# A change to a kernel

A Trainium2 kernel in raw Bass. Each change is traced through the code before it is run; then its result is given, and at the end why.

## The inputs

From the reference program:

~~~python
kernel_name = 'mk_xattn_ffn_d2_seqx_r4_08d087'
~~~

The reference program's inputs, by name, type and shape:

~~~text
x: float32 [8, 112, 256]
ctx_512: float32 [8, 375, 128]
L0_xattn_Wq: float32 [256, 256]
L0_xattn_bq: float32 [256]
L0_xattn_Wk: float32 [128, 256]
L0_xattn_bk: float32 [256]
L0_xattn_Wv: float32 [128, 256]
L0_xattn_bv: float32 [256]
L0_ffn_gate_W: float32 [8, 256]
L0_ffn_W_gate: float32 [8, 1024, 256]
L0_ffn_W_up: float32 [8, 1024, 256]
L0_ffn_W_down: float32 [8, 256, 1024]
L1_xattn_Wq: float32 [256, 256]
L1_xattn_bq: float32 [256]
L1_xattn_Wk: float32 [128, 256]
L1_xattn_bk: float32 [256]
L1_xattn_Wv: float32 [128, 256]
L1_xattn_bv: float32 [256]
L1_xattn_Wo: float32 [256, 256]
L1_xattn_bo: float32 [256]
L1_ffn_w1: float32 [8, 1024, 256]
L1_ffn_w2: float32 [8, 256, 512]
L1_ffn_router_w: float32 [8, 256]
~~~

## The kernel

This version passes the check below. Parts that the changes do not touch are left out, as marked.

~~~python
from contextlib import ExitStack
import concourse.bass as bass
from concourse import mybir
ALU = mybir.AluOpType
ACT = mybir.ActivationFunctionType
F32 = mybir.dt.float32
F16 = mybir.dt.float16
I32 = mybir.dt.int32
U32 = mybir.dt.uint32
AX = mybir.AxisListType
ds = bass.ds
B, T, D = 8, 112, 256
KEYS, C = 375, 128
KC, NKC = 125, 3
KD = D // 128
E = 8
TOPK = 2
HEADS, DK = 16, 16
HP = 4
# ... lines 20 to 25 left out
EW = KD * 2 * FC + (FC // 128) * D
WSCALE = 256.0
# ... lines 28 to 30 left out
SINK_TURNS = (SINK_ITERS - 2) // SINK_SEGS
assert SINK_SEGS * SINK_TURNS + 2 == SINK_ITERS
class Chain:
    def __init__(self, eng, sem):
        self.eng, self.sem, self.base, self.n = eng, sem, 0, 0
    def __call__(self, ins):
        self.n += 1
        ins.then_inc(self.sem, 1)
        self.eng.wait_ge(self.sem, self.base + self.n)
    def enter(self, i, per, start):
        self.base, self.n = start + i * per, 0
    def leave(self, per, trips, start):
        assert self.n == per, (self.n, per)
        self.base, self.n = start + trips * per, 0
# ... lines 45 to 47 left out
class Step:
# ... lines 49 to 51 left out
        return self.i * 4 + (self.k + n)
    @property
    def at(self):
        return self + 0
class Batch:
    def __init__(self, i, k):
# ... lines 58 to 63 stand in the diff
        return b.i * (2 * per) + (b.k * per + n)
    return b * per + n
# ... lines 66 to 72 stand in the diff
    if isinstance(b, Batch) or b in range(1, B):
        first = count(b, len(BOTH), 2 * len(NEXT) - len(BOTH))
    else:
        first = {-1: 0, 0: len(NEXT), B: B * len(BOTH) - len(TAIL)}[b]
    return first + order.index(name)
def norm_count(b, second):
    if second:
        return count(b, 2, 2 * B + 4) if isinstance(b, Batch) or b < B - 2 else 2 * B + b + B + 1
    return count(b, 2, 2 * B - 1) if isinstance(b, Batch) or b > 1 else 2 * B + b + 1
def unit_bank(kind, name):
    return 6 + [kind[h] for h in sorted(kind)].index(name) % 2
def slot3(h):
    return 1 if h == HEADS - 1 else h % 3
def before3(h):
    return {0: -4, 1: -1, 2: -2, HEADS - 1: HEADS - 3}.get(h, h - 3)
def build(nc, a):
    ctx = ExitStack()
    with ctx:
        def sb(name, shape, dt=F32):
            return ctx.enter_context(nc.sbuf_tensor(name, shape, dt))
        sems = {}
        def S(name):
            if name not in sems:
                sems[name] = ctx.enter_context(nc.semaphore(name))
            return sems[name]
        pb = [ctx.enter_context(nc.psum_tensor(f"bank{i}", [128, 512], F32)) for i in range(8)]
# ... lines 99 to 104 stand in the diff
        wlo = sb("wlo", [128, 2, E * EW], F16)
        stage = sb("stage", [128, 2, EW])
        ident = sb("ident", [128, 128])
        ones = sb("ones", [128, 128])
        lower16 = sb("lower16", [T, T], F16)
        ones16 = sb("ones16", [T, T], F16)
        lower = sb("lower", [T, T])
        ctT = sb("ctT", [128, 2, KEYS])
        bq0 = sb("bq0", [128, KD])
# ... lines 114 to 127 stand in the diff
        xnb = sb("xnb", [T, 2, D])
        stats = sb("stats", [T, 2, 6])
        mv = sb("mv", [T, 2, 2])
        vare = sb("vare", [T, 2, 1])
        rstd = sb("rstd", [T, 2, 1])
        carrier = sb("carrier", [T, 4, 1])
# ... lines 134 to 141 left out
        upd = sb("upd", [T, 2, D])
        zT = sb("zT", [C, 2, T])
# ... lines 144 to 146 left out
        msk = sb("msk", [T, B, E], F16)
        m1h = sb("m1h", [T, B, E], F16)
        m2h = sb("m2h", [T, B, E], F16)
# ... lines 150 to 173 left out
        hThi = sb("hThi", [128, 2, FC // 128, 128], F16)
        hTlo = sb("hTlo", [128, 2, FC // 128, 128], F16)
        REGION = 10752
        region = sb("region", [128, REGION])
        XT = TILES * KD * 128
        xThi = region[:, 0:XT // 2].bitcast(F16).rearrange("p (s k n) -> p s k n", k=KD, n=128)
        xTlo = region[:, XT // 2:XT].bitcast(F16).rearrange("p (s k n) -> p s k n", k=KD, n=128)
        yacc = region[:, XT:XT + TILES * D].rearrange("p (s d) -> p s d", d=D)
        yg = whi[0:T, 1, 0:2 * TOPK * B * D].bitcast(F32).rearrange("p (k b d) -> p k b d", k=TOPK, b=B)
        at = [0]
        def carve(p, *dims):
            n = 1
            for v in dims:
                n *= v
            v = region[0:p, at[0]:at[0] + n]
            at[0] += n
            assert at[0] <= REGION, at
            if len(dims) == 1:
                return v
            names = "abcd"[:len(dims)]
            return v.rearrange(f"p ({' '.join(names)}) -> p {' '.join(names)}",
                               **{k: d for k, d in zip(names[1:], dims[1:])})
        def carve16(p, *dims):
            n = 1
            for v in dims:
                n *= v
            v = carve(p, (n + 1) // 2).bitcast(F16)[:, 0:n]
            names = "abcd"[:len(dims)]
            return v.rearrange(f"p ({' '.join(names)}) -> p {' '.join(names)}",
                               **{k: d for k, d in zip(names[1:], dims[1:])})
        NP = 4
        probs = carve(T, NP, KEYS)
        both = at[0]
        probsT = carve(KC, 2, NKC, T)
        ctN = carve(KC, 2, NKC, C)
        wq0T = carve(128, KD, D)
# ... lines 210 to 227 stand in the diff
        def bc(ap, shape):
            return ap.to_broadcast(shape) if hasattr(ap, "to_broadcast") else ap.broadcast(shape)
        block = ctx.enter_context(nc.Block())
        NPH = sum(PHASES)
        def w_src(c0):
# ... lines 233 to 240 left out
        def results(eng, lay):
            eng.wait_ge(S("y_acc"), TILES * sum(PHASES[:lay + 1]))
            eng.dma_start(ys_dram.rearrange("(s p) d -> p s d", p=SLOTS), yacc).then_inc(S("ys_out"), 16)
        @block.sync
        def _(sp):
# ... lines 246 to 259 stand in the diff
                    sp.dma_start(ctN[:, u, :, :], a["ctxN"][:, ds(i * 2 + u, 1), :, :].rearrange(
                        "p o j c -> p (o j) c")).then_inc(S(f"ctx_in{u}"), 16)
            def chunk_in(c, v, wait):
                if wait is not None:
                    sp.wait_ge(S("w_hi"), wait * 2)
                    sp.wait_ge(S("w_lo"), wait * 2)
                sp.dma_start(stage[:, v, :], a["wst"][:, ds(c, 1), :].rearrange("p o n -> p (o n)")
                             ).then_inc(S(f"w_in{v}"), 16)
            for u in range(2):
                ctx_in(0, 0, u, None)
            for v in range(2):
                chunk_in(v, v, None)
            with sp.Fori(1, 4) as i:
                for u in range(2):
                    ctx_in(0, i, u, i * 2 - 1 + u)
                for v in range(2):
                    chunk_in(i * 2 + v, v, i * 2 + v - 1)
            for u in range(2):
                sp.wait_ge(S("z_ps"), B)
                ctx_in(1, 0, u, None)
            rows_in(sp, 0)
            with sp.Fori(E // 2, (PHASES[0] + 1) * E // 2) as i:
# ... lines 282 to 290 stand in the diff
                    chunk_in(i * 2 + v, v, i * 2 + v - 1)
            results(sp, 1)
            for b in range(0, B, 2):
                sp.wait_ge(S("x_done"), b + 2)
                sp.dma_start(a["out"][b:b + 2].rearrange("b t d -> t b d"), x[:, b:b + 2, :]
                             ).then_inc(S("out_done"), 16)
            sp.wait_ge(S("out_done"), 16 * B // 2)
        @block.gpsimd
        def _(pool):
# ... lines 300 to 305 left out
            pool.memset(ones[:], 1.0).then_inc(S("const"), 1)
# ... lines 307 to 318 left out
            zeros = whi[:, 1, 0:2 * TILES * D].bitcast(F32)
            g(pool.memset(zeros, 0.0))
            pool.dma_start(xg_dram.rearrange("(s p) d -> p s d", p=SLOTS),
                           zeros.rearrange("p (s d) -> p s d", d=D)).then_inc(S("zeroed"), 16)
# ... lines 323 to 326 left out
            def widen(n):
                pool.wait_ge(S("rc_ready"), n)
                pool.tensor_tensor(rce[:].rearrange("p (h d) -> p h d", h=HEADS),
                                   rc1[:].unsqueeze(2).to_broadcast([T, HEADS, 2 * DK]),
                                   ones[0:T, 0:2 * DK].unsqueeze(1).to_broadcast([T, HEADS, 2 * DK]),
                                   ALU.mult).then_inc(S("rc_wide"), 1)
            def gather(b):
                for k in range(TOPK):
                    pool.indirect_dma_start(
# ... lines 336 to 358 stand in the diff
                        for half in range(2):
                            for u in range(2):
                                root(i * 4 + (half * 2 + u + 1), u)
                else:
                    gather(0)
                    gather(1)
# ... lines 365 to 385 stand in the diff
                pool.wait_ge(S("slots_ready"), lay + 1)
                pool.wait_ge(S("zeroed"), 16)
                pool.wait_ge(S("xn_kept"), B * (lay + 1) + 1)
                for k in range(TOPK):
                    for b in range(B):
# ... lines 391 to 397 left out
        def pipeline(A, Bf, Cf, extra=None, eng=None):
            def step(s, par):
                A(s, par, None)
                Bf(Step(s.i, s.k - 1) if isinstance(s, Step) else s - 1, 1 - par)
                Cf(Step(s.i, s.k - 2) if isinstance(s, Step) else s - 2, par)
# ... lines 403 to 407 left out
            with eng.Fori(0, 4) as i:
# ... lines 409 to 411 left out
                        extra(i, q // 2, q % 2)
            step(TILES - 1, 0)
            last = TILES - 1
            Bf(last, last % 2)
            Cf(last - 1, (last - 1) % 2)
# ... lines 417 to 423 stand in the diff
            for k in range(KD):
                for e in range(KD):
                    pe.matmul(f[:, k * C:(k + 1) * C], wq0T[:, e, k * 128:(k + 1) * 128], wk0T[:, e, :],
                              start=(e == 0), stop=(e == KD - 1))
            for e in range(KD):
                pe.matmul(f[:, 2 * C:2 * C + 1], wk0T[:, e, :], bq0[:, e:e + 1], start=(e == 0), stop=(e == 1))
            for k in range(KD):
                for e in range(KD):
                    pe.matmul(f[:, 2 * C + 1 + k:2 * C + 2 + k], wq0T[:, e, k * 128:(k + 1) * 128],
                              bk0[:, e:e + 1], start=(e == 0), stop=(e == 1))
            for e in range(KD):
                last = pe.matmul(f[:, 2 * C + 3:2 * C + 4], bq0[:, e:e + 1].to_broadcast([128, 128]),
                                 bk0[:, e:e + 1], start=(e == 0), stop=(e == 1))
            for m in range(HP):
                last = pe.matmul(pb[6][0:T, 0:D], bv1[:, m:m + 1].to_broadcast([128, T]), wo1[:, m, :],
# ... lines 439 to 441 left out
            def turn(lay, i, half):
                for u in range(2):
                    n = i * 4 + half * 2 + u + 1 + lay * 2 * B
# ... lines 445 to 449 left out
            def route(lay, i):
                for u in range(2):
                    pe.wait_ge(S("xnT_sb"), i * 4 + 2 + u + 1 + lay * 2 * B)
                    for k in range(KD):
                        last = pe.matmul(pb[4 + u][0:T, 256:256 + E], xnT[:, u, k, :], router[:, lay, k, :],
                                         start=(k == 0), stop=(k == 1))
                    last.then_inc(S("logit_ps"), 1)
            with pe.Fori(0, 4) as i:
# ... lines 458 to 468 left out
                for u in range(2):
                    n = i * 2 + u + 1
                    pe.wait_ge(S("a_sb"), n)
                    pe.wait_ge(S(f"ctx_in{u}"), i * 32 + 32)
# ... lines 473 to 523 left out
            def experts(lay):
# ... lines 525 to 538 left out
                for p in range(PHASES[lay]):
# ... lines 540 to 558 left out
                    def st_at(st, s, k):
                        if isinstance(s, int):
                            return st[:, s, k, :]
                        return st[:, ds(s.at, 1), k, :].rearrange("p o n -> p (o n)")
                    def turn_h(s, par):
                        pe.wait_ge(S("h_ready"), s + (G + 1))
                        if G or not isinstance(s, int) or s >= 2:
# ... lines 566 to 570 left out
                    def down(s, par):
                        off = pe.snap(expert_at(s), min_val=0, max_val=(E - 1) * EW)
                        pe.wait_ge(S("hT_lo"), s + (G + 1))
                        if G or not isinstance(s, int) or s >= 2:
                            pe.wait_ge(S("y_acc"), s + (G - 1))
                        n = 0
                        for k in range(FC // 128):
                            for st, mvg in ((hThi, whi), (hThi, wlo), (hTlo, whi)):
                                last = pe.matmul(pb[4 + par][:, 0:D], st[:, par, k, :],
                                                 mvg[:, w, ds(off + KD * 2 * FC + k * D, D)],
# ... lines 581 to 585 left out
            experts(0)
            def taken(name, of):
                if name in ("xnT1", "xnT2"):
                    pe.wait_ge(S("xnT_sb"), norm_count(of, int(name == "xnT2")))
                elif name == "q":
                    pe.wait_ge(S("q_in"), count(of, 1, 1))
# ... lines 592 to 598 stand in the diff
                    pe.wait_ge(S("wo_used"), count(of, 1, 1))
                else:
                    pe.wait_ge(S("la_ready"), count(of, 1, B + 1))
            def unit(b, kind, name, of):
                w = pb[unit_bank(kind, name)]
                u = parity(of)
                order = [kind[h] for h in sorted(kind)]
                before = order.index(name) - 2
# ... lines 607 to 613 stand in the diff
                    half = int(name == "xnT2")
                    pe.wait_ge(S("ln_ready"), norm_count(of, half))
                    for k in range(KD):
                        last = pe.transpose(w[:, k * T:(k + 1) * T], xnb[:, half, k * 128:(k + 1) * 128],
# ... lines 618 to 636 stand in the diff
                    pe.wait_ge(S("rc_wide"), count(of, 1, 1))
                    for m in range(HP):
                        last = pe.transpose(w[:, m * T:(m + 1) * T], rce[:, m * 128:(m + 1) * 128],
                                            ident[0:T, 0:T])
                elif name == "wo":
                    pe.wait_ge(S("cat_ready"), count(of, 1, 1))
                    for m in range(HP):
                        last = pe.matmul(w[0:T, 0:D], catT[:, m * T:(m + 1) * T], wo1[:, m, :],
                                         start=(m == 0), stop=(m == HP - 1))
                else:
                    pe.wait_ge(S("xnT_sb"), norm_count(of, 1))
                    for k in range(KD):
                        last = pe.matmul(w[0:T, 0:E], xnT[:, 1, k, :], router[:, 1, k, :],
# ... lines 650 to 667 stand in the diff
                    pe.wait_ge(S("eT_lo"), count(b, HEADS, h - 1))
                for j in range(NKC):
                    last = pe.transpose(pb[3 + h % 2][0:KC, j * T:(j + 1) * T],
                                        probs[:, h % NP, j * KC:(j + 1) * KC], ident[0:T, 0:T])
                last.then_inc(S("eT_ps"), 1)
            def values(b, h):
                u = parity(b)
                pe.wait_ge(S("eT_lo"), count(b, HEADS, h + 1))
                if h == 0:
                    pe.wait_ge(S("v_sb"), count(b, 2, 2))
                    if isinstance(b, Batch) or b > 0:
                        pe.wait_ge(S("cat_ready"), count(b, 1, 0))
                r = 32 * (h % HP)
                to = pb[5][r:r + 2 * DK, (h // HP) * T:(h // HP + 1) * T]
                for n, half in enumerate((eThi, eTlo)):
                    for j in range(NKC):
                        last = pe.matmul(to, v1h[:, u * NKC + j, h, :, :].rearrange("p a d -> p (a d)"),
                                         half[:, slot3(h), j * T:(j + 1) * T],
                                         start=(n == 0 and j == 0), stop=(n == 1 and j == NKC - 1))
                last.then_inc(S("av_ps"), 1)
            def heads(b, kind, first=False, final=False):
                for h in range(HEADS):
                    if h + 2 < HEADS:
                        scores(b, h + 2)
                    elif not final:
                        scores(b + 1, h + 2 - HEADS)
# ... lines 694 to 696 left out
                    elif not first:
                        values(b + -1, HEADS + h - 2)
                    if h in kind:
                        unit(b, kind, kind[h], b + 1 if kind[h] in NEXT.values() else b + -1)
            pe.wait_ge(S("ln_ready"), norm_count(0, 0))
            for name in NEXT.values():
                unit(-1, NEXT, name, 0)
            scores(0, 0)
            scores(0, 1)
            heads(0, NEXT, first=True)
# ... lines 707 to 717 left out
        def _(act):
# ... lines 719 to 732 left out
            with act.Fori(0, 4) as i:
                xnT_out(0, i, 0)
                for u in range(2):
                    act.wait_ge(S("a_ps"), i * 2 + u + 1)
                    nc.scalar.activation(aT[:, u, :], pb[6 + u][:, 0:T], ACT.Identity,
                                         bias=fold[:, 2 * C:2 * C + 1]).then_inc(S("a_sb"), 1)
# ... lines 739 to 774 left out
            def experts(lay):
# ... lines 776 to 780 left out
                for p in range(PHASES[lay]):
# ... lines 782 to 791 left out
                    def hT_high(s, par):
                        act.wait_ge(S("hT_ps"), s + (G + 1))
                        if G or not isinstance(s, int) or s >= 2:
# ... lines 795 to 797 left out
                    def split(i, v, half):
                        w_hi(((ph + 1) % 2, i * 2 + v), v, i + (ph + 1) * (E // 2), half)
                    pipeline(silu, hT_high, lambda s, par: None, split if ph + 1 < NPH else None, act)
# ... lines 801 to 803 left out
            def unit(b, kind, name, of):
                n = unit_count(b, kind, name)
                u, w = parity(of), pb[unit_bank(kind, name)]
# ... lines 807 to 809 left out
                if name in ("xnT1", "xnT2"):
                    half = int(name == "xnT2")
                    nc.scalar.copy(xnT[:, half, :, :].rearrange("p k t -> p (k t)"), w[:, 0:KD * T]
                                   ).then_inc(S("xnT_sb"), 1)
                    if half:
                        nc.scalar.copy(xn_of(of), xnb[:, 1, :]).then_inc(S("xn_kept"), 1)
                elif name in ("v0", "v1"):
                    for j in ((0, 1), (2,))[int(name == "v1")]:
                        last = nc.scalar.copy(v1h[:, u * NKC + j, :, 0, :],
                                              w[0:KC, (j % 2) * D:(j % 2) * D + D].rearrange(
                                                  "p (h d) -> p h d", d=DK))
                    last.then_inc(S("v_hi"), 1)
# ... lines 822 to 828 stand in the diff
                    nc.scalar.copy(rcT[:], w[:, 0:HP * T]).then_inc(S("rcT_sb"), 1)
            def xn_of(b):
                if isinstance(b, Batch):
                    return xn[:, ds(b.i * 2 + b.k, 1), :].rearrange("p o d -> p (o d)")
                return xn[:, b, :]
            def exponent(b, h):
                act.wait_ge(S("nb1_ready"), count(b, HEADS, h + 1))
                nc.scalar.activation(probs[:, h % NP, :], pb[slot3(h)][0:T, 0:KEYS], ACT.Exp,
                                     bias=nb1[:, h:h + 1], accum_out=rs1[:, parity(b), h:h + 1]
                                     ).then_inc(S("e_ready"), 1)
            def eT_high(b, h):
                act.wait_ge(S("eT_ps"), count(b, HEADS, h + 1))
                if isinstance(b, Batch) or b > 0 or h >= 3:
                    act.wait_ge(S("av_ps"), count(b, HEADS, before3(h) + 1))
                nc.scalar.copy(eThi[:, slot3(h), :], pb[3 + h % 2][0:KC, 0:NKC * T]).then_inc(S("eT_hi"), 1)
            def heads(b, kind, first=False, final=False):
                for h in range(HEADS):
                    if h + 1 < HEADS:
# ... lines 847 to 849 left out
                    if h - 1 in kind:
                        unit(b, kind, kind[h - 1], b + 1 if kind[h - 1] in NEXT.values() else b + -1)
                    eT_high(b, h)
            for name in NEXT.values():
                unit(-1, NEXT, name, 0)
            exponent(0, 0)
            heads(0, NEXT, first=True)
            with act.Fori(0, (B - 2) // 2) as i:
                heads(Batch(i, 1), BOTH)
                heads(Batch(i, 2), BOTH)
# ... lines 860 to 863 left out
            experts(1)
        @block.vector
        def _(dve):
            ch = Chain(dve, S("dve_step"))
            dve.wait_ge(S("fold_ps"), 1)
# ... lines 869 to 875 stand in the diff
            ch(nc.vector.tensor_copy(ones16[:], ones[0:T, 0:T]))
            def carry(u):
                nc.vector.memset(carrier[:, u, :], 0.0)
            ch(nc.vector.scalar_tensor_tensor(bo1[:], pb[6][0:T, 0:D], 0.5, bo1[:], ALU.mult, ALU.add))
            ch(nc.vector.tensor_scalar(bq1s[:], bq1[:], DK ** -0.5, None, ALU.mult))
            def xb(i, u):
                return x[:, ds(i * 2 + u, 1), :].rearrange("p o d -> p (o d)")
            def norm(lay, i, half):
                for u in range(2):
                    n = i * 4 + half * 2 + u + 1 + lay * 2 * B
# ... lines 886 to 889 left out
                    nc.vector.tensor_scalar(vare[:, u, :], mv[:, u, 1:2], EPS, None, ALU.add
                                            ).then_inc(S("var_ready"), 1)
                for u in range(2):
                    n = i * 4 + half * 2 + u + 1 + lay * 2 * B
                    dve.wait_ge(S("rstd_ready"), n)
                    if half == 0:
                        kept = i * 2 + lay * B + 1
                        dve.wait_ge(S("xn_kept"), kept)
                    nc.vector.tensor_scalar(xnb[:, u, :], xb(i, u), mv[:, u, 0:1], rstd[:, u, :],
                                            ALU.subtract, ALU.mult).then_inc(S("ln_ready"), 1)
            def logits(lay, i):
                for u in range(2):
                    dve.wait_ge(S("logit_ps"), i * 2 + u + 1 + lay * B)
                    nc.vector.tensor_scalar(la[:, ds(i * 2 + u, 1), :].rearrange("p o e -> p (o e)"),
                                            pb[4 + u][0:T, 256:256 + E], -1.0 / SINK_EPS if lay == 0 else 1.0,
                                            None, ALU.mult).then_inc(S("la_ready"), 1)
            def w_lo(w, e, chunk, v, m, half):
                at = ds(e * EW + half * (EW // 2), EW // 2)
                dve.wait_ge(S(f"w_in{v}"), m * 16 + 16)
                dve.wait_ge(S("w_hi"), chunk * 2 + (1 + half))
                nc.vector.scalar_tensor_tensor(wlo[:, w, at], stage[:, v, half * (EW // 2):(half + 1) * (EW // 2)],
                                               WSCALE, whi[:, w, at], ALU.mult, ALU.subtract
                                               ).then_inc(S("w_lo"), 1)
            per = 2 * (2 * 2) + 2 * 2 + 2 * 2
            start = ch.now
            with dve.Fori(0, 4) as i:
                ch.enter(i, per, start)
                norm(0, i, 0)
                for u in range(2):
                    n = i * 2 + u + 1
                    dve.wait_ge(S("a_ps"), n)
                    nc.vector.tensor_scalar(qbk[:, u, :], pb[2 + u][0:T, 400:401], fold[0:T, 2 * C + 3:2 * C + 4],
                                            None, ALU.add).then_inc(S("qbk_ready"), 1)
# ... lines 923 to 938 left out
                for u in range(2):
# ... lines 940 to 944 left out
                    nc.vector.tensor_tensor(xb(i, u), xb(i, u), upd[:, u, :], ALU.add).then_inc(S("x_upd"), 1)
# ... lines 946 to 956 left out
            def routing(lay):
                a_in, a_out = S("act_in"), S("act_out")
                if lay == 0:
                    ch(nc.vector.tensor_reduce(rr[:], la[:], AX.X, ALU.max))
                    nc.vector.tensor_tensor(la[:], la[:], over_e(rr), ALU.subtract).then_inc(a_in, 1)
                    dve.wait_ge(a_out, 1)
                    nc.vector.tensor_reduce(rr[:], pi[:], AX.X, ALU.add).then_inc(a_in, 1)
# ... lines 964 to 973 left out
                    nc.vector.tensor_tensor(la[:], la[:], over_b(cl[:]), ALU.subtract).then_inc(a_in, 1)
# ... lines 975 to 980 left out
                    nc.vector.tensor_tensor(la[:], la[:], over_b(cc[:]), ALU.subtract).then_inc(a_in, 1)
# ... lines 982 to 993 left out
                    start, per = ch.now, 5 * SINK_TURNS + 2
                    with dve.Fori(0, SINK_SEGS) as j:
# ... lines 996 to 1001 left out
                        nc.vector.tensor_tensor(la[:], la[:], over_b(tmp[:, 0, :]), ALU.add).then_inc(a_in, 1)
# ... lines 1003 to 1005 left out
                else:
                    ch(nc.vector.tensor_reduce(rr[:], la[:], AX.X, ALU.max))
                    nc.vector.tensor_tensor(la[:], la[:], over_e(rr), ALU.subtract).then_inc(a_in, 1)
# ... lines 1009 to 1025 left out
                nc.vector.tensor_tensor(msk[:], m1h[:], m2h[:], ALU.add).then_inc(S("mask_ready"), 1)
# ... lines 1027 to 1042 left out
                for k, hot in enumerate((m1h, m2h)):
                    ch(nc.vector.tensor_tensor(tmp[:], slotv[:], hot[:], ALU.mult))
                    ch(nc.vector.tensor_reduce(sf[:], tmp[:], AX.X, ALU.add))
                    ins = nc.vector.tensor_copy(slot[:, k, :], sf[:])
                    if k == 0:
                        ch(ins)
                ins.then_inc(S("slots_ready"), 1)
            def experts(lay):
# ... lines 1051 to 1057 left out
                for p in range(PHASES[lay]):
# ... lines 1059 to 1075 left out
                    def add(s, par):
                        dve.wait_ge(S("y_ps"), s + (G + 1))
                        to = yacc[:, s, :] if isinstance(s, int) else yacc[:, ds(s.at, 1), :].rearrange("p o d -> p (o d)")
                        if p == 0:
                            ins = nc.vector.tensor_scalar(to, pb[4 + par][:, 0:D], 1.0 / WSCALE, None, ALU.mult)
                        else:
                            ins = nc.vector.scalar_tensor_tensor(to, pb[4 + par][:, 0:D], 1.0 / WSCALE, to,
                                                                 ALU.mult, ALU.add)
                        ins.then_inc(S("y_acc"), 1)
                    def split(i, v, half):
                        w_lo((ph + 1) % 2, i * 2 + v, i * 2 + (v + (ph + 1) * E), v, i + (ph + 1) * (E // 2), half)
                    pipeline(product, hT_low, add, split if ph + 1 < NPH else None, dve)
            def combine(lay, b):
                dve.wait_ge(S(f"gathered{b}"), 16 * TOPK * (lay + 1))
                ch(nc.vector.scalar_tensor_tensor(x[:, b, :], yg[:, 0, b, :], wtop[:, lay, 0, b:b + 1],
                                                  x[:, b, :], ALU.mult, ALU.add))
                ins = nc.vector.scalar_tensor_tensor(x[:, b, :], yg[:, 1, b, :], wtop[:, lay, 1, b:b + 1],
                                                     x[:, b, :], ALU.mult, ALU.add)
                if lay == 0:
                    ch(ins)
                else:
                    ins.then_inc(S("x_done"), 1)
# ... lines 1098 to 1100 left out
            def x_of(b):
                if isinstance(b, Batch):
                    return x[:, ds(b.i * 2 + b.k, 1), :].rearrange("p o d -> p (o d)")
                return x[:, b, :]
            def spread(b, u, part):
# ... lines 1106 to 1112 left out
                else:
                    dve.wait_ge(S("mean_ready"), norm_count(b, u) + (-2 * B))
                    nc.vector.tensor_scalar(vare[:, u, :], mv[:, u, 1:2], EPS, None, ALU.add
                                            ).then_inc(S("var_ready"), 1)
            def normal(b, second):
                dve.wait_ge(S("rstd_ready"), norm_count(b, second))
                nc.vector.tensor_scalar(xnb[:, second, :], x_of(b), mv[:, second, 0:1], rstd[:, second, :],
                                        ALU.subtract, ALU.mult).then_inc(S("ln_ready"), 1)
            def unit(b, kind, name, of):
                n = unit_count(b, kind, name)
                u, w = parity(of), pb[unit_bank(kind, name)]
                if name in ("xnT1", "xnT2") or name[0] == "k":
                    return
# ... lines 1126 to 1133 stand in the diff
                    for j in ((0, 1), (2,))[int(name == "v1")]:
                        last = nc.vector.tensor_tensor(
                            v1h[:, u * NKC + j, :, 1, :], w[0:KC, (j % 2) * D:(j % 2) * D + D].rearrange(
                                "p (h d) -> p h d", d=DK), v1h[:, u * NKC + j, :, 0, :], ALU.subtract)
                    last.then_inc(S("v_sb"), 1)
                elif name == "rcT":
                    dve.wait_ge(S("av_ps"), count(of, HEADS, HEADS))
                    dve.wait_ge(S("rcT_sb"), count(of, 1, 1))
                    nc.vector.tensor_tensor(catT[:], pb[5][:, 0:HP * T], rcT[:], ALU.mult
                                            ).then_inc(S("cat_ready"), 1)
                elif name == "wo":
                    dve.wait_ge(S("unit_ps"), n + 1)
                    nc.vector.tensor_tensor(upd[:, 0, :], w[0:T, 0:D], bo1[:], ALU.add).then_inc(S("wo_used"), 1)
                    dve.wait_ge(S("wo_used"), count(of, 1, 1))
                    ch(nc.vector.tensor_tensor(x_of(of), x_of(of), upd[:, 0, :], ALU.add))
                else:
                    dve.wait_ge(S("unit_ps"), n + 1)
                    to = la[:, ds(of.i * 2 + of.k, 1), :].rearrange("p o e -> p (o e)") \
                        if isinstance(of, Batch) else la[:, of, :]
                    nc.vector.tensor_copy(to, w[0:T, 0:E]).then_inc(S("la_ready"), 1)
            def maximum(b, h):
                dve.wait_ge(S("ss_ps"), count(b, HEADS, h + 1))
                nc.vector.tensor_reduce(nb1[:, h:h + 1], pb[slot3(h)][0:T, 0:KEYS], AX.X, ALU.max,
                                        negate=True).then_inc(S("nb1_ready"), 1)
            def eT_low(b, h):
                dve.wait_ge(S("eT_hi"), count(b, HEADS, h + 1))
                nc.vector.tensor_tensor(eTlo[:, slot3(h), :], pb[3 + h % 2][0:KC, 0:NKC * T],
                                        eThi[:, slot3(h), :], ALU.subtract).then_inc(S("eT_lo"), 1)
            def over_sums(b):
                dve.wait_ge(S("e_ready"), count(b, HEADS, HEADS))
                nc.vector.reciprocal(rc1[:], rs1[:, parity(b), :]).then_inc(S("rc_ready"), 1)
            def heads(b, kind, first=False, final=False):
                for h in range(HEADS):
                    name = kind.get(h - 1)
                    of = b + 1 if name in NEXT.values() else b + -1
                    if name in ("q", "wo", "logits"):
                        unit(b, kind, name, of)
                    if h + 2 < HEADS:
# ... lines 1172 to 1197 left out
            heads(0, NEXT, first=True)
            per = 2 * 1
            start = ch.now
            with dve.Fori(0, (B - 2) // 2) as i:
                ch.enter(i, per, start)
                heads(Batch(i, 1), BOTH)
                heads(Batch(i, 2), BOTH)
            ch.leave(per, (B - 2) // 2, start)
# ... lines 1206 to 1218 left out
def kernel(**inputs):
    import numpy as np
    import concourse.bacc as bacc
    from concourse.bass_utils import run_bass_kernel_spmd as run
    f = {k: np.asarray(v) for k, v in inputs.items()}
    def chunks(w, k):
        return w.reshape(k, 128, -1).transpose(1, 0, 2)
    def pad_heads(w):
        r = w.reshape(w.shape[0], HEADS, DK)
        return np.concatenate([r, r], axis=2).reshape(w.shape[0], 2 * HEADS * DK)
    ctx = f["ctx_512"]
    arr = {
        "x": f["x"],
        "ctxT": ctx.transpose(2, 0, 1),
        "ctxN": ctx.reshape(B, NKC, KC, C).transpose(2, 0, 1, 3),
        "wq0T": chunks(f["L0_xattn_Wq"].T, KD),
        "wk0T": chunks(f["L0_xattn_Wk"].T, KD),
        "wv0": f["L0_xattn_Wv"],
# ... lines 1237 to 1248 stand in the diff
    }
    w1, w2 = f["L1_ffn_w1"], f["L1_ffn_w2"]
    inter = w1.shape[1] // 2
    layers = ((f["L0_ffn_W_gate"], f["L0_ffn_W_up"], f["L0_ffn_W_down"]), (w1[:, :inter], w1[:, inter:], w2))
    stream = []
    for (gate, up, down), n in zip(layers, PHASES):
        for p in range(n):
            for e in range(E):
                g = chunks(gate[e, p * FC:(p + 1) * FC].T, KD)
                u = chunks(up[e, p * FC:(p + 1) * FC].T, KD)
                d = chunks(down[e][:, p * FC:(p + 1) * FC].T, FC // 128)
                gu = np.concatenate([g, u], axis=2).reshape(128, -1)
# ... lines 1261 to 1267 stand in the diff
        arrays[f"in_{name}"] = v
        aps[name] = nc.dram_tensor(f"in_{name}", v.shape, mybir.dt.from_np(v.dtype), kind="ExternalInput").ap()
    aps["out"] = nc.dram_tensor("out_x", (B, T, D), F32, kind="ExternalOutput").ap()
    build(nc, aps)
    r = run(nc, [arrays], core_ids=[0])
    return r.results[0]["out_x"]
~~~

## The check

Each version is built for the chip and then run in the instruction-level simulator with its race detector on. The run must end, and the outputs must be finite and agree with the reference within bounds. A version can fail by a data race, a semaphore race, a deadlock, NaN or inf, wrong values, a read of memory that it has not written, or a refusal by the build. The simulator fills memory that was never written with NaN and refuses most reads of bytes that still belong to an earlier tile.

## Change 1, to the kernel above

~~~diff
--- before.py
+++ after.py
@@ -58,6 +58,10 @@
         self.i, self.k = i, k
     def __add__(self, n):
         return Batch(self.i, self.k + n)
+def pair(b, per):
+    if isinstance(b, Batch):
+        return b.i * per + (b.k // 2 + 1) * per
+    return (b // 2 + 1) * per
 def count(b, per, n):
     if isinstance(b, Batch):
         assert b.k * per + n >= 0
@@ -66,7 +70,7 @@
 def parity(b):
     return (b.k if isinstance(b, Batch) else b) % 2
 TAIL = {0: "rcT", 3: "wo", 12: "xnT2", 14: "logits"}
-NEXT = {1: "v0", 5: "xnT1", 6: "v1", 7: "q", 8: "k0", 9: "k1", 10: "k2", 11: "k3"}
+NEXT = {1: "k0", 2: "k1", 5: "xnT1", 6: "v0", 7: "q", 8: "v1"}
 BOTH = {**TAIL, **NEXT}
 def unit_count(b, kind, name):
     order = [kind[h] for h in sorted(kind)]
@@ -99,6 +103,8 @@
         pall = None
         xg_dram = nc.dram_tensor("expert_rows", [TILES * SLOTS, D], F32, kind="Internal").ap()
         ys_dram = nc.dram_tensor("expert_results", [TILES * SLOTS, D], F32, kind="Internal").ap()
+        k_dram = nc.dram_tensor("key_halves", [2, 2, D, KEYS], F16, kind="Internal").ap()
+        q_dram = nc.dram_tensor("query_halves", [2, 2, D, T], F16, kind="Internal").ap()
         x = sb("x", [T, B, D])
         xn = sb("xn", [T, B, D])
         whi = sb("whi", [128, 2, E * EW], F16)
@@ -114,14 +120,13 @@
         bk0 = sb("bk0", [128, KD])
         bv0 = sb("bv0", [T, D])
         fold = sb("fold", [128, 2 * C + 4])
-        wq1 = sb("wq1", [128, KD, HP * 128])
-        wk1 = sb("wk1", [C, HP * 128])
+        wq1 = sb("wq1", [128, KD, D])
+        wk1 = sb("wk1", [C, D])
         wv1 = sb("wv1", [C, D])
         wo1 = sb("wo1", [128, HP, D])
-        bq1 = sb("bq1", [128, HP])
-        bq1s = sb("bq1s", [128, HP])
-        bk1 = sb("bk1", [128, HP])
-        lowrow = sb("lowrow", [128, 1])
+        bq1 = sb("bq1", [128, KD])
+        bq1s = sb("bq1s", [128, KD])
+        bk1 = sb("bk1", [128, KD])
         bv1 = sb("bv1", [128, HP])
         bo1 = sb("bo1", [T, D])
         router = sb("router", [128, 2, KD, E])
@@ -210,18 +215,18 @@
         wk0T = carve(128, KD, C)
         wv0 = carve(C, D)
         at[0] = both
-        kst = carve16(128, 2 * HP, KEYS)
-        kf = carve(128, HP, KEYS)
-        kmh = carve16(128, KEYS)
-        qf = carve(128, HP, T)
-        qhi = carve16(128, 2 * HP, T)
-        qlo = carve16(128, 2 * HP, T)
+        kst = carve16(128, 2 * (HEADS // 2), KEYS)
+        qst = carve16(128, 2 * (HEADS // 2), T)
+        kf = carve(128, KD, KEYS)
+        khl = carve16(128, 2 * KD, KEYS)
+        qf = carve(128, KD, T)
+        qhl = carve16(128, 2 * KD, T)
         v1h = carve16(KC, 2 * NKC, HEADS, 2, DK)
         eThi = carve16(KC, 3, NKC * T)
         eTlo = carve16(KC, 3, NKC * T)
         rce = carve(T, HEADS * 2 * DK)
-        rcT = carve(128, HP * T)
-        catT = carve(128, HP * T)
+        rcT = sb("rcT", [128, HP * T])
+        catT = sb("catT", [128, HP * T])
         nb1 = carve(T, HEADS)
         rs1 = carve(T, 2, HEADS)
         rc1 = carve(T, HEADS)
@@ -246,14 +251,14 @@
             sp.dma_start(x[:], a["x"].rearrange("b t d -> t b d")).then_inc(S("x_in"), 16)
             for dst, src in ((wq0T, "wq0T"), (wk0T, "wk0T"), (wv0, "wv0"), (bq0, "bq0"), (bk0, "bk0"),
                              (bv0, "bv0"), (wq1, "wq1"), (wk1, "wk1"), (wv1, "wv1"), (wo1, "wo1"),
-                             (bq1, "bq1"), (bk1, "bk1"), (bv1, "bv1"), (bo1, "bo1"), (router, "router"), (lowrow, "lowrow")):
+                             (bq1, "bq1"), (bk1, "bk1"), (bv1, "bv1"), (bo1, "bo1"), (router, "router")):
                 sp.dma_start(dst[:], a[src]).then_inc(S("weights_in"), 16)
             def ctx_in(lay, i, u, wait):
                 if wait is not None:
                     if lay == 0:
                         sp.wait_ge(S("z_ps"), wait)
                     else:
-                        sp.wait_ge(S("k_sb"), wait * HP)
+                        sp.wait_ge(S("v_sb"), wait * 2)
                 sp.dma_start(ctT[:, u, :], a["ctxT"][:, ds(i * 2 + u, 1), :].rearrange("p o k -> p (o k)")
                              ).then_inc(S(f"ctx_in{u}"), 16)
                 if lay == 0:
@@ -282,9 +287,27 @@
                 for v in range(2):
                     chunk_in(i * 2 + v, v, i * 2 + v - 1)
             results(sp, 0)
-            with sp.Fori(1, 4) as i:
-                for u in range(2):
-                    ctx_in(1, i, u, i * 2 - 1 + u)
+            def stack(b, what, halves, dram, to):
+                u = parity(b)
+                sp.wait_ge(S(f"{what}_halves"), count(b, 1, 1))
+                sp.dma_start(dram[u].rearrange("s (m p) k -> p (s m) k", m=KD), halves[:]
+                             ).then_inc(S(f"{what}_out"), 16)
+                sp.wait_ge(S(f"{what}_out"), count(b, 16, 16))
+                for m in range(KD):
+                    for piece, half in enumerate((0, 1, 0) if what == "k" else (0, 0, 1)):
+                        r = 64 * m + piece * DK
+                        sp.dma_start(to[r:r + DK, u * (HEADS // 2):(u + 1) * (HEADS // 2), :],
+                                     dram[u, half, m * 128:(m + 1) * 128, :].rearrange("(t d) k -> d t k", d=DK)
+                                     ).then_inc(S(f"{what}_stack{u}"), 16)
+            def stacks(b):
+                stack(b, "k", khl, k_dram, kst)
+                stack(b, "q", qhl, q_dram, qst)
+            stacks(0)
+            stacks(1)
+            with sp.Fori(0, 3) as i:
+                for u in range(2):
+                    ctx_in(1, i + 1, u, i * 2 + (1 + u))
+                    stacks(Batch(i, 2 + u))
             rows_in(sp, 1)
             with sp.Fori((PHASES[0] + 1) * E // 2, NPH * E // 2) as i:
                 for v in range(2):
@@ -336,23 +359,21 @@
                         out=yg[:, k, b, :], out_offset=None, in_=ys_dram,
                         in_offset=bass.IndirectOffsetOnAxis(ap=slot[:, k, b:b + 1], axis=0),
                     ).then_inc(S(f"gathered{b}"), 16)
-            def q_halves(b):
-                u = parity(b)
-                pool.wait_ge(S("q_in"), count(b, 1, 1))
-                pool.tensor_tensor(qhi[:, u * HP:(u + 1) * HP, :], qf[:], ones[:, 0:1].unsqueeze(2).to_broadcast(
-                    [128, HP, T]), ALU.mult).then_inc(S("q_hi"), 1)
-                pool.wait_ge(S("q_hi"), count(b, 1, 1))
-                pool.tensor_tensor(qlo[:, u * HP:(u + 1) * HP, :], qf[:], qhi[:, u * HP:(u + 1) * HP, :],
-                                   ALU.subtract).then_inc(S("q_sb"), 1)
-            def k_halves(b, m):
-                pool.wait_ge(S("k_in"), count(b, HP, m + 1))
-                if isinstance(b, Batch) or b or m:
-                    pool.wait_ge(S("k_sb"), count(b, HP, m))
-                pool.tensor_tensor(kmh[:], kf[:, m, :], lowrow[:].to_broadcast([128, KEYS]), ALU.mult
-                                   ).then_inc(S("k_hi"), 1)
-                pool.wait_ge(S("k_hi"), count(b, HP, m + 1))
-                pool.tensor_tensor(kst[:, parity(b) * HP + m, :], kf[:, m, :], kmh[:], ALU.subtract
-                                   ).then_inc(S("k_sb"), 1)
+            def split(b, what, whole, halves, n):
+                for m in range(KD):
+                    pool.wait_ge(S(f"{what}_in"), count(b, n, (m + 1) * n // KD))
+                    if m == 0 and (isinstance(b, Batch) or b > 0):
+                        pool.wait_ge(S(f"{what}_out"), count(b, 16, 0))
+                    pool.tensor_tensor(halves[:, m, :], whole[:, m, :],
+                                       ones[:, 0:1].to_broadcast([128, whole.shape[2]]), ALU.mult
+                                       ).then_inc(S(f"{what}_high"), 1)
+                    pool.wait_ge(S(f"{what}_high"), count(b, KD, m + 1))
+                    ins = pool.tensor_tensor(halves[:, KD + m, :], whole[:, m, :], halves[:, m, :], ALU.subtract)
+                    if m < KD - 1:
+                        ins.then_inc(S(f"{what}_low"), 1)
+                        pool.wait_ge(S(f"{what}_low"), count(b, 1, 1))
+                    else:
+                        ins.then_inc(S(f"{what}_halves"), 1)
             for lay in range(2):
                 if lay == 0:
                     with pool.Fori(0, 4) as i:
@@ -365,21 +386,18 @@
                     root(2 * B + 1, 0)
                     for b in range(2, B):
                         gather(b)
-                    q_halves(0)
-                    for m in range(HP):
-                        k_halves(0, m)
+                    split(0, "k", kf, khl, KD)
+                    split(0, "q", qf, qhl, 1)
                     root(2 * B + 2, 0)
-                    q_halves(1)
-                    for m in range(HP):
-                        k_halves(1, m)
+                    split(1, "k", kf, khl, KD)
+                    split(1, "q", qf, qhl, 1)
                     with pool.Fori(0, (B - 2) // 2) as i:
                         for b in (Batch(i, 1), Batch(i, 2)):
                             widen(count(b, 1, 0))
                             root(norm_count(b + 1, 0), 0)
+                            split(b + 1, "k", kf, khl, KD)
+                            split(b + 1, "q", qf, qhl, 1)
                             root(norm_count(b + -1, 1), 1)
-                            q_halves(b + 1)
-                            for m in range(HP):
-                                k_halves(b + 1, m)
                     for b in (B - 2, B - 1):
                         widen(b + 1)
                         root(norm_count(b, 1), 1)
@@ -417,7 +435,7 @@
             Cf(last, last % 2)
         @block.tensor
         def _(pe):
-            pe.wait_ge(S("weights_in"), 16 * 16)
+            pe.wait_ge(S("weights_in"), 16 * 15)
             pe.wait_ge(S("const"), 7)
             pe.wait_ge(S("pool_step"), 4)
             f = pb[7]
@@ -592,7 +610,7 @@
                 elif name in ("v0", "v1"):
                     pe.wait_ge(S("v_sb"), count(of, 2, 1 + int(name == "v1")))
                 elif name[0] == "k":
-                    pe.wait_ge(S("k_in"), count(of, HP, int(name[1]) + 1))
+                    pe.wait_ge(S("k_in"), count(of, KD, int(name[1]) + 1))
                 elif name == "rcT":
                     pe.wait_ge(S("rcT_sb"), count(of, 1, 1))
                 elif name == "wo":
@@ -607,7 +625,7 @@
                 if before >= 0:
                     taken(order[before], b + 1 if order[before] in NEXT.values() else b + -1)
                 elif before == -2 and (isinstance(b, Batch) or b >= 0):
-                    taken("k3", b if isinstance(b, Batch) or b < B else b + -1)
+                    taken("v1", b if isinstance(b, Batch) or b < B else b + -1)
                     if isinstance(b, Batch) or b >= 2:
                         taken("logits", b + -2)
                 if name in ("xnT1", "xnT2"):
@@ -618,19 +636,18 @@
                                             ident[0:T, 0:T])
                 elif name == "q":
                     pe.wait_ge(S("xnT_sb"), norm_count(of, 0))
-                    for m in range(HP):
+                    for m in range(KD):
                         for k in range(KD):
                             last = pe.matmul(w[:, m * T:(m + 1) * T], wq1[:, k, m * 128:(m + 1) * 128],
                                              xnT[:, 0, k, :], start=(k == 0), stop=(k == 1))
                 elif name in ("v0", "v1"):
-                    if name == "v0":
-                        trips = of.i * 16 + (of.k // 2) * 16 if isinstance(of, Batch) else of // 2 * 16
-                        pe.wait_ge(S(f"ctx_in{u}"), trips + (4 * 32 + 16))
                     for j in ((0, 1), (2,))[int(name == "v1")]:
                         last = pe.matmul(w[0:KC, (j % 2) * D:(j % 2) * D + D], ctT[:, u, j * KC:(j + 1) * KC],
                                          wv1[:], start=True, stop=True)
                 elif name[0] == "k":
                     m = int(name[1])
+                    if m == 0:
+                        pe.wait_ge(S(f"ctx_in{u}"), pair(of, 16) + 4 * 32)
                     last = pe.matmul(w[:, 0:KEYS], wk1[:, m * 128:(m + 1) * 128], ctT[:, u, :],
                                      start=True, stop=True)
                 elif name == "rcT":
@@ -650,18 +667,15 @@
                                          start=(k == 0), stop=(k == 1))
                 last.then_inc(S("unit_ps"), 1)
             def scores(b, h):
-                r, m, u = 32 * (h % HP), h // HP, parity(b)
+                r, t, u = 64 * (h // (HEADS // 2)), h % (HEADS // 2), parity(b)
                 if isinstance(b, Batch) or b > 0 or h >= 3:
                     pe.wait_ge(S("e_ready"), count(b, HEADS, before3(h) + 1))
                 if h == 0:
-                    pe.wait_ge(S("q_sb"), count(b, 1, 1))
-                if h % HP == 0:
-                    pe.wait_ge(S("k_sb"), count(b, HP, m + 1))
-                to = pb[slot3(h)][0:T, 0:KEYS]
-                pe.matmul(to, qhi[r:r + 2 * DK, u * HP + m, :], kst[r:r + 2 * DK, u * HP + m, :],
-                          start=True, stop=False)
-                pe.matmul(to, qlo[r:r + DK, u * HP + m, :], kst[r:r + DK, u * HP + m, :],
-                          start=False, stop=True).then_inc(S("ss_ps"), 1)
+                    pe.wait_ge(S(f"k_stack{u}"), pair(b, 16 * 6))
+                    pe.wait_ge(S(f"q_stack{u}"), pair(b, 16 * 6))
+                at = u * (HEADS // 2) + t
+                pe.matmul(pb[slot3(h)][0:T, 0:KEYS], qst[r:r + 3 * DK, at, :], kst[r:r + 3 * DK, at, :],
+                          start=True, stop=True).then_inc(S("ss_ps"), 1)
             def turn_p(b, h):
                 pe.wait_ge(S("e_ready"), count(b, HEADS, h + 1))
                 if isinstance(b, Batch) or b > 0 or h >= 2:
@@ -822,7 +836,7 @@
                 elif name[0] == "k":
                     m = int(name[1])
                     if isinstance(of, Batch) or of > 0:
-                        act.wait_ge(S("k_sb"), count(of, HP, m + 1 - HP))
+                        act.wait_ge(S("k_halves"), count(of, 1, 0))
                     nc.scalar.activation(kf[:, m, :], w[:, 0:KEYS], ACT.Identity, bias=bk1[:, m:m + 1]
                                          ).then_inc(S("k_in"), 1)
                 else:
@@ -869,7 +883,7 @@
             nc.vector.tensor_copy(fold[:], pb[7][:, 0:2 * C + 4]).then_inc(S("fold_sb"), 1)
             dve.wait_ge(S("fold_sb"), 1)
             dve.wait_ge(S("x_in"), 16)
-            dve.wait_ge(S("weights_in"), 16 * 16)
+            dve.wait_ge(S("weights_in"), 16 * 15)
             dve.wait_ge(S("const"), 7)
             dve.wait_ge(S("pool_step"), 5)
             ch(nc.vector.tensor_copy(lower16[:], lower[:]))
@@ -1126,8 +1140,8 @@
                 if name == "q":
                     dve.wait_ge(S("unit_ps"), n + 1)
                     nc.vector.scalar_tensor_tensor(
-                        qf[:], w[:, 0:HP * T].rearrange("p (m t) -> p m t", t=T), DK ** -0.5,
-                        bq1s[:].unsqueeze(2).to_broadcast([128, HP, T]), ALU.mult, ALU.add
+                        qf[:], w[:, 0:KD * T].rearrange("p (m t) -> p m t", t=T), DK ** -0.5,
+                        bq1s[:].unsqueeze(2).to_broadcast([128, KD, T]), ALU.mult, ALU.add
                         ).then_inc(S("q_in"), 1)
                 elif name in ("v0", "v1"):
                     dve.wait_ge(S("v_hi"), count(of, 2, 1 + int(name == "v1")))
@@ -1237,12 +1251,12 @@
         "bq0": f["L0_xattn_bq"].reshape(KD, 128).T,
         "bk0": f["L0_xattn_bk"].reshape(KD, 128).T,
         "bv0": np.broadcast_to(f["L0_xattn_bv"], (T, D)),
-        "wq1": chunks(pad_heads(f["L1_xattn_Wq"]), KD),
-        "wk1": pad_heads(f["L1_xattn_Wk"]),
+        "wq1": chunks(f["L1_xattn_Wq"], KD),
+        "wk1": f["L1_xattn_Wk"],
         "wv1": f["L1_xattn_Wv"],
         "wo1": chunks(pad_heads(f["L1_xattn_Wo"].T).T, HP),
-        "bq1": pad_heads(f["L1_xattn_bq"][None])[0].reshape(HP, 128).T,
-        "bk1": pad_heads(f["L1_xattn_bk"][None])[0].reshape(HP, 128).T,
+        "bq1": f["L1_xattn_bq"].reshape(KD, 128).T,
+        "bk1": f["L1_xattn_bk"].reshape(KD, 128).T,
         "bv1": pad_heads(f["L1_xattn_bv"][None])[0].reshape(HP, 128).T,
         "bo1": np.broadcast_to(f["L1_xattn_bo"], (T, D)),
         "router": np.stack([chunks(f["L0_ffn_gate_W"].T, KD), chunks(f["L1_ffn_router_w"].T, KD)], axis=1),
@@ -1261,7 +1275,6 @@
                 stream.append(np.concatenate([gu, d.reshape(128, -1)], axis=1))
     arr["wst"] = np.stack(stream, axis=1)
     nc = bacc.Bacc("TRN2", target_bir_lowering=False, num_devices=1)
-    arr["lowrow"] = ((np.arange(128) // DK) % 2).astype(np.float32).reshape(128, 1)
     arrays, aps = {}, {}
     for name, v in arr.items():
         v = np.ascontiguousarray(v)
~~~

### Trace

1. The diff in order.
 - `pair` is added: a count for semaphores kept per parity.
 - `NEXT` becomes k0 at 1, k1 at 2, xnT1 at 5, v0 at 6, q at 7, v1 at 8.
 - `k_dram` and `q_dram` are internal DRAM tensors [2,2,D,K] in F16.
 - wq1, wk1, bq1, bq1s and bk1 shrink to D columns or KD entries; `lowrow` goes.
 - Carve: kst and qst (16 slots), kf, khl, qf, qhl are laid out anew; rcT and catT move to `sb`.
 - SP: the weights list loses lowrow; `ctx_in` waits on v_sb; `stack`/`stacks` write DRAM and then 6 pieces each to kst and qst.
 - Pool: `split` replaces `q_halves` and `k_halves`, and its calls move.
 - PE: weights count 15; `taken` uses KD and v1; q runs over KD; the ctx wait moves from v0 to k0; `scores` becomes one matmul of 48 rows.
 - Act: kf waits on k_halves. DVE: weights count 15; qf is written for KD. Host: arrays are unpadded.

2. `pair`: for b = 0, 1, 2, 7 with per 96 it gives 96, 96, 192, 384. `Batch(0,2)` gives 0+(1+1)*96 = 192 and `Batch(2,3)` gives 192+192 = 384. Each stack call makes KD*3 = 6 transfers of 16 on `k_stack{u}`, which is 96. The counts agree.

3. Weights: the list holds wq0T, wk0T, wv0, bq0, bk0, bv0, wq1, wk1, wv1, wo1, bq1, bk1, bv1, bo1, router. That is 15, matching `16 * 15` in both places.

4. Carve: probs takes 4*375 = 1500 words. Then kst 3000, qst 896, kf 750, khl 750, qf 224, qhl 224, v1h 1536, eThi and eTlo 1008, rce 512, nb1, rs1 and rc1 64. The total is 10464, under REGION 10752. SBUF outside it gains 3584 bytes for rcT and catT and loses 2048+1024 plus a few: growth near 0.5 KiB, so the sum is skipped.

5. Context: layer 0 puts 4*32 = 128 on each `ctx_in{u}`. k0 waits for 128+16 at batches 0 and 1, and 128+64 at 7. `ctx_in(1, i + 1, u, i * 2 + (1 + u))` waits v_sb for (2i+1+u)*2; at i=0,u=0 that is 2, so batch 0's v1 has been consumed. k0, k1 and v0 precede v1 on PE, and the Trainium skill's TensorE page states that matmuls complete in program order. Nothing overwrites ctT early.

6. Stack layout: head h lies at channels 16h = 128m+16t, with m = h//8. Pieces land at r = 64m, +16, +32. kst holds high, low, high and qst holds high, high, low, so one 48-row product gives three terms. Rows start at 0 or 64 and both operands start alike. A legal shape, and the DRAM views regroup evenly since D = 2*128.

7. Could a stack overwrite kst while scores still read that parity? Batch b+1's k0 is issued in heads(b) at h=1, after scores(b-1, 15). Its completion leads through unit_ps, k_in and k_halves to the transfer. In-order matmul completion closes this.

8. Does SP stall in a ring? stacks(b) needs k and q of b, made in heads(b-1) at h=1, 2 and 7; the next ctx_in needs only v_sb of batch b-1; scores(b,0) comes at h=14 of heads(b-1). Each need is met by earlier work, so no cycle appears.

9. Pool `split`, the k case. `pool.wait_ge(S(f"{what}_in"), count(b, n, (m + 1) * n // KD))` with n = KD = 2 gives 1 at m=0 and 2 at m=1 for batch 0. Act increments k_in once per m after writing kf[:, m], so both reads are covered.

10. The q case is called as `split(0, "q", qf, qhl, 1)`, n = 1. DVE writes all of qf in one instruction and increments q_in once. At m=0 the expression is (0+1)*1//2 = 0, so the wait is q_in >= 0 for batch 0. At m=1 it is 2*1//2 = 1. For batch 1 the values are 1 and 2; for batch 7, 7 and 8. So at m=0 the wait covers the previous batch only.
 Is qf[:, 0, :] ordered by something else? The remaining wait at m=0 is `q_out` at count(b, 16, 0): the previous batch's transfer, skipped at b=0. The preceding Pool instructions are split(b, "k"), which need k_in only.

11. Does k finishing imply that q is written? For batch 0 the PE order is k0, k1, xnT1, v0, q, v1. k1's result releases split(0,"k"), which runs to k_halves without touching q. DVE's q waits for unit_ps of the fifth unit, which itself needs xnT_sb of batch 0. Nothing carries DVE's q write to Pool before the m=0 read of `whole[:, 0, :]`. Middle trip, Batch(0,1): split of batch 2 k is released by h=1 and 2, while q is at h=7; the same holds. The read and the write of qf[:, 0, :] are therefore unordered, on every batch.

12. What bytes would the read find? At batch 0, qf lies at words 6896 to 7119 of region, a buffer shared with layer 0's expert data; the exact span of yacc rests on TILES, whose line is left out. At later batches it holds the previous queries. Wrong high halves would then reach qhl and the scores too, but only as the result of the unordered pair.

13. Is the reverse hazard closed, DVE writing qf for b+1 while Pool reads b? PE issues q(b+1) after scores(b,0), which waits for `q_stack`, which follows q_halves(b). That direction is closed.

14. Forecast: counts, space, layout and queue order hold, but the m=0 wait for queries floors to the preceding batch's count, so Pool reads qf[:, 0, :] with nothing ordering it against DVE's write. That is certain on every schedule, and the race detector should meet it before the values are compared; wrong values rank second.

Verdict before the run: it fails with a data race (chance of passing: 3 in 100).

### Result

The version failed with a data race.

~~~text
RaceCondition: Single-core race (core 0)
READ(region) without proper synchronization with prior op WRITE(region) which is DVE instruction #708, but this READ is only synchronized with DVE instructions through #705.
Prior Instruction I-8818 : DVE TensorScalarPtr wait:S[unit_ps]>=5 out=[dt.float32@region_set+6896:[[10752, 128], [1, 224]]] in=[dt.float32@bank6_set:[[512, 128], [1, 224]], 0.25, dt.float32@bq1s_set:[[2, 128], [1, 2], [0, 112]]] op0=AluOpType.mult reverse0=False op1=AluOpType.add reverse1=False apply_transpose=False is_tensor_scalar_addr=False is_scalar_tensor_tensor=True is_tensor_tensor_scan=False negate_second_output=False  update:S[q_in]++1
Current Instruction I-491 :  PL TensorTensor wait:S[q_in]>=0 out=[dt.float16@region_set+14240:[[21504, 128], [1, 112]]] in=[dt.float32@region_set+6896:[[10752, 128], [1, 112]], dt.float32@ones_set:[[128, 128], [0, 112]]] op=AluOpType.mult  update:S[q_high]++1
~~~

## Trying a fix

Step 10 found this fault. The message's I-491 is Pool's m=0 high half with `wait:S[q_in]>=0`, reading region+6896, `qf[:, 0, :]`; I-8818 is the DVE write that raises `q_in`. The repair must round the per-m share up, leaving k's 1 and 2 unchanged.

~~~diff
--- before.py
+++ after.py
@@ -362,5 +362,5 @@
             def split(b, what, whole, halves, n):
                 for m in range(KD):
-                    pool.wait_ge(S(f"{what}_in"), count(b, n, (m + 1) * n // KD))
+                    pool.wait_ge(S(f"{what}_in"), count(b, n, ((m + 1) * n + KD - 1) // KD))
                     if m == 0 and (isinstance(b, Batch) or b > 0):
                         pool.wait_ge(S(f"{what}_out"), count(b, 16, 0))
~~~

With n = 1 both m now wait for b+1, the count of the one DVE write of `qf`; with n = 2 the shares stay 1 and 2. The later wait blocks Pool before `root(norm_count(b + -1, 1), 1)`, but m=1 already blocked it there, so no new cycle comes from the patch. The remaining risk is a fault that this race hid: a left-out DVE order that wants the second root before its q unit, or the new stacks' values. Passing is more likely. Chance of passing: 80 in 100.

The patched version passed the check.

The run confirms that the rounded-up wait closes the race and that the forecast's doubts, a left-out DVE order and the values of the new stacks, do not show in the simulator; the patched version was not run on a chip. The patch cures the fault. It gives up no safe overlap, since one DVE instruction writes all of `qf`, and the waits for keys stay 1 and 2. The printed code shows no second place to mend.

## Why change 1 failed

Unless something else orders the read after the write, a wait before the read must count the increment of the instruction that writes the bytes; a share of one increment cannot be waited for, so it rounds up. The rule comes from the Trainium skill's architecture page: engines run in parallel and order only through semaphores. Before the change, `q_halves` waited for `q_in` at `count(b, 1, 1)` before its first read of `qf`. A chip would be harmed too: Pool could split stale or foreign bytes into the high half of the queries (not run).

The trace in hindsight. Steps 10 and 11 decided it: the floor at m=0, and no other path from DVE's query write to Pool's first read. Step 4's total recounts to 10464. Step 7's "Batch b+1's k0 is issued in heads(b) at h=1, after scores(b-1, 15)" names a true order. Step 1 gives both DRAM tensors one shape, but `q_dram` is `[2, 2, D, T]` and only `k_dram` ends in `KEYS`; the verdict does not rest on this. Another slip is in step 10: `split(b, "k")` does not need `k_in` only, since it also waits on its own `k_high` and `k_low` and, past batch 0, on `k_out`; none of these carries the query write of its batch, so the conclusion holds. Step 7 joins PE's order to the waits through `unit_ps`, `k_in` and `k_halves`; the printed `k_out` wait in `stack` comes after these, before the pieces are written to `kst`. The span of yacc in step 12 rested on a left-out line. The patched version's pass bears out, for the simulator, what the trace says of the stacks and of the ring of waits.

To carry over. When one helper replaces two and takes the producer's increments per batch as a parameter, evaluate its wait for each caller: an integer division that floors to zero leaves the first piece unguarded when one increment covers several pieces.
